# Attention and output-projection stage: row-maximum scaling and half of the second layer norm's statistics moved from the vector engine to the scalar engine, and weight-scale work moved earlier

A Trainium2 kernel in raw Bass, reviewed for correctness before it was run.

## The reference

~~~python
import numpy as np
import jax
import jax.numpy as jnp
def _softmax(x, axis=-1):
    return jax.nn.softmax(x, axis=axis)
def _gelu(x):
    return jax.nn.gelu(x, approximate=True)
def _silu(x):
    return jax.nn.silu(x)
def _sigmoid(x):
    return jax.nn.sigmoid(x)
def _layernorm(x, axis=-1, eps=1e-05):
    m = jnp.mean(x, axis=axis, keepdims=True)
    v = jnp.var(x, axis=axis, keepdims=True)
    return (x - m) / jnp.sqrt(v + eps)
def _scatter_add(tgt, idx, src, axis=0):
    return tgt.at[idx].add(src)
def _segment_sum(src, seg, n):
    return jax.ops.segment_sum(src, seg, n)
kernel_name = 'mk_flamingo_gated_d1_seqx_r2_ab2b24'
def setup_inputs(seed: int=0):
    np.random.seed(seed)
    _w = jnp.asarray
    def _rec_inputs():
        import jax
        import jax.numpy as jnp
        _rk = jax.random.key(seed)
        x = -0.0002928 + 1 * jax.random.normal(jax.random.fold_in(_rk, 1), (4, 1024, 512), jnp.float32)
        _lenS = 1024 - jax.random.randint(jax.random.fold_in(_rk, 7), (4,), 0, max(1, 1024 // 4) + 1, jnp.int32)
        _lenS2 = 1024 - jax.random.randint(jax.random.fold_in(_rk, 8), (4,), 0, max(1, 1024 // 4) + 1, jnp.int32)
        _ctx_1024P = jax.random.normal(jax.random.fold_in(_rk, 11), (4, 16, 512), jnp.float32)
        _ctx_1024c = jax.random.dirichlet(jax.random.fold_in(_rk, 511), 0.3 * jnp.ones((16,), jnp.float32), (4, 1024))
        _ctx_1024t = jnp.einsum('bsk,bkd->bsd', _ctx_1024c, _ctx_1024P)
        _ctx_1024t = _ctx_1024t * jax.lax.rsqrt(jnp.mean(jnp.square(_ctx_1024t)) + 1e-12) * 0.953939
        ctx_1024 = 4.13588e-05 + 0.999923 * (_ctx_1024t + 0.3 * jax.random.normal(jax.random.fold_in(_rk, 611), (4, 1024, 512), jnp.float32))
        _validS = jnp.arange(1024)[None, :] < _lenS[:, None]
        _validS2 = jnp.arange(1024)[None, :] < _lenS2[:, None]
        _causal = jnp.tril(jnp.ones((1024, 1024), dtype=bool))
        mask_BxS2_ik0 = jnp.where(jnp.broadcast_to(_validS2[:, :], (4, 1024)), 0, 1).astype(jnp.int32)
        _g = jax.random.normal(jax.random.fold_in(_rk, 9001), (2, 1), jnp.float32)
        _g = jnp.sign(_g) * jnp.maximum(jnp.abs(_g), 1.0) + (_g == 0) * 1.0
        g_xattn = _g[0]
        g_ffn = _g[1]
        return (x, ctx_1024, mask_BxS2_ik0, g_xattn, g_ffn)
    x, ctx_1024, mask_BxS2_ik0, g_xattn, g_ffn = _rec_inputs()
    def _L0_xattn_setup():
        import jax, jax.numpy as jnp
        import numpy as np
        import math
        D_MODEL = 512
        N_HEADS = 16
        D_K = D_MODEL // N_HEADS
        key = jax.random.key(seed)
        ks = jax.random.split(key, 12)
        B, SQ, SK = (4, 512, 1024)
        s = 1.0 / math.sqrt(D_MODEL)
        inp = {'query': jax.random.normal(ks[0], (B, SQ, D_MODEL), jnp.float32), 'key_value': jax.random.normal(ks[1], (B, SK, D_MODEL), jnp.float32), 'mask': jax.random.randint(ks[2], (B, SK), 0, 2, jnp.int32), 'Wq': jax.random.normal(ks[3], (D_MODEL, D_MODEL), jnp.float32) * s, 'bq': jnp.zeros((D_MODEL,), jnp.float32), 'Wk': jax.random.normal(ks[4], (D_MODEL, D_MODEL), jnp.float32) * s, 'bk': jnp.zeros((D_MODEL,), jnp.float32), 'Wv': jax.random.normal(ks[5], (D_MODEL, D_MODEL), jnp.float32) * s, 'bv': jnp.zeros((D_MODEL,), jnp.float32), 'Wo': jax.random.normal(ks[6], (D_MODEL, D_MODEL), jnp.float32) * s, 'bo': jnp.zeros((D_MODEL,), jnp.float32)}
        return inp
    _L0_xattn_all = _L0_xattn_setup()
    _L0_xattn_in = {k: v for k, v in _L0_xattn_all.items() if k in ('Wq', 'bq', 'Wk', 'bk', 'Wv', 'bv', 'Wo', 'bo')}
    del _L0_xattn_all
    def _L0_ffn_setup():
        import jax, jax.numpy as jnp
        import numpy as np
        QMIN, QMAX = (-128.0, 127.0)
        def _affine_quantize(x):
            amin, amax = (jnp.min(x), jnp.max(x))
            scale = jnp.maximum((amax - amin) / 255.0, 1e-08)
            zp = jnp.clip(jnp.round(-amin / scale) + QMIN, QMIN, QMAX)
            q = jnp.clip(jnp.round(x / scale) + zp, QMIN, QMAX)
            return (q, scale, zp)
        def _sym_quantize(w):
            scale = jnp.maximum(jnp.max(jnp.abs(w)) / 127.0, 1e-08)
            q = jnp.clip(jnp.round(w / scale), -127.0, 127.0)
            return (q, scale)
        def _qlinear(x, W, b):
            xq, sx, zx = _affine_quantize(x)
            wq, sw = _sym_quantize(W)
            acc = jnp.einsum('bsh,oh->bso', xq - zx, wq)
            return acc * (sx * sw) + b
        key = jax.random.key(seed)
        k1, k2, k3, k4, k5 = jax.random.split(key, 5)
        d, h = (512, 2048)
        x = jax.random.normal(k1, (4, 2048, d), dtype=jnp.float32)
        W1 = jax.random.normal(k2, (h, d), dtype=jnp.float32) * (1.0 / np.sqrt(d))
        b1 = jax.random.normal(k3, (h,), dtype=jnp.float32) * 0.02
        W2 = jax.random.normal(k4, (d, h), dtype=jnp.float32) * (1.0 / np.sqrt(h))
        b2 = jax.random.normal(k5, (d,), dtype=jnp.float32) * 0.02
        return {'x': x, 'W1': W1, 'b1': b1, 'W2': W2, 'b2': b2}
    _L0_ffn_all = _L0_ffn_setup()
    _L0_ffn_in = {k: v for k, v in _L0_ffn_all.items() if k in ('W1', 'b1', 'W2', 'b2')}
    del _L0_ffn_all
    return {'x': x, 'ctx_1024': ctx_1024, 'mask_BxS2_ik0': mask_BxS2_ik0, 'g_xattn': g_xattn, 'g_ffn': g_ffn, 'L0_xattn_Wq': _L0_xattn_in['Wq'], 'L0_xattn_bq': _L0_xattn_in['bq'], 'L0_xattn_Wk': _L0_xattn_in['Wk'], 'L0_xattn_bk': _L0_xattn_in['bk'], 'L0_xattn_Wv': _L0_xattn_in['Wv'], 'L0_xattn_bv': _L0_xattn_in['bv'], 'L0_xattn_Wo': _L0_xattn_in['Wo'], 'L0_xattn_bo': _L0_xattn_in['bo'], 'L0_ffn_W1': _L0_ffn_in['W1'], 'L0_ffn_b1': _L0_ffn_in['b1'], 'L0_ffn_W2': _L0_ffn_in['W2'], 'L0_ffn_b2': _L0_ffn_in['b2']}
def reference(x, ctx_1024, mask_BxS2_ik0, g_xattn, g_ffn, L0_xattn_Wq, L0_xattn_bq, L0_xattn_Wk, L0_xattn_bk, L0_xattn_Wv, L0_xattn_bv, L0_xattn_Wo, L0_xattn_bo, L0_ffn_W1, L0_ffn_b1, L0_ffn_W2, L0_ffn_b2):
    import jax
    import jax.numpy as jnp
    def _L0_xattn_ref(query, key_value, mask, Wq, bq, Wk, bk, Wv, bv, Wo, bo):
        import jax, jax.numpy as jnp
        import numpy as np
        import math
        D_MODEL = 512
        N_HEADS = 16
        D_K = D_MODEL // N_HEADS
        B, SQ, _ = query.shape
        SK = key_value.shape[1]
        scale = math.sqrt(D_K)
        def proj(x, W, b):
            y = jnp.einsum('bsd,ed->bse', x, W) + b
            return y.reshape(x.shape[0], x.shape[1], N_HEADS, D_K).transpose(0, 2, 1, 3)
        Q = proj(query, Wq, bq)
        K = proj(key_value, Wk, bk)
        V = proj(key_value, Wv, bv)
        scores = jnp.einsum('bhqd,bhkd->bhqk', Q, K) / scale
        m = mask[:, None, None, :] == 0
        scores = jnp.where(m, jnp.float32(-1000000000.0), scores)
        attn = jax.nn.softmax(scores, axis=-1)
        ctx = jnp.einsum('bhqk,bhkd->bhqd', attn, V)
        ctx = ctx.transpose(0, 2, 1, 3).reshape(B, SQ, D_MODEL)
        out = jnp.einsum('bsd,ed->bse', ctx, Wo) + bo
        return out
    def _L0_ffn_ref(x, W1, b1, W2, b2):
        import jax, jax.numpy as jnp
        import numpy as np
        QMIN, QMAX = (-128.0, 127.0)
        def _affine_quantize(x):
            amin, amax = (jnp.min(x), jnp.max(x))
            scale = jnp.maximum((amax - amin) / 255.0, 1e-08)
            zp = jnp.clip(jnp.round(-amin / scale) + QMIN, QMIN, QMAX)
            q = jnp.clip(jnp.round(x / scale) + zp, QMIN, QMAX)
            return (q, scale, zp)
        def _sym_quantize(w):
            scale = jnp.maximum(jnp.max(jnp.abs(w)) / 127.0, 1e-08)
            q = jnp.clip(jnp.round(w / scale), -127.0, 127.0)
            return (q, scale)
        def _qlinear(x, W, b):
            xq, sx, zx = _affine_quantize(x)
            wq, sw = _sym_quantize(W)
            acc = jnp.einsum('bsh,oh->bso', xq - zx, wq)
            return acc * (sx * sw) + b
        h = _qlinear(x, W1, b1)
        h = jax.nn.gelu(h, approximate=False)
        out = _qlinear(h, W2, b2)
        return out
    x = x + jnp.tanh(g_xattn[0]) * _L0_xattn_ref(_layernorm(x, axis=-1), ctx_1024, mask_BxS2_ik0, L0_xattn_Wq, L0_xattn_bq, L0_xattn_Wk, L0_xattn_bk, L0_xattn_Wv, L0_xattn_bv, L0_xattn_Wo, L0_xattn_bo)
    x = x + jnp.tanh(g_ffn[0]) * _L0_ffn_ref(_layernorm(x, axis=-1), L0_ffn_W1, L0_ffn_b1, L0_ffn_W2, L0_ffn_b2)
    return x
_drawn_inputs = setup_inputs
def setup_inputs(seed=0):
    import zlib
    import numpy as np
    out = dict(_drawn_inputs(seed))
    spreads = {'L0_xattn_bq': (0.0, 0.311),
     'L0_xattn_bk': (0.0, 0.8),
     'L0_xattn_bv': (0.0, 0.1),
     'L0_xattn_bo': (0.0, 0.1)}
    factors = {'L0_ffn_b1': 3.17, 'L0_ffn_b2': 3.939}
    for name, (base, spread) in spreads.items():
        noise = np.random.default_rng([zlib.crc32(name.encode()), seed]).standard_normal(out[name].shape)
        drawn = base * np.exp(spread * noise) if base else spread * noise
        out[name] = jnp.asarray(drawn.astype(out[name].dtype))
    for name, factor in factors.items():
        out[name] = (out[name] * factor).astype(out[name].dtype)
    return out
~~~

## The kernel before

This version passed the check below.

Parts that the change does not touch are left out, as marked.

~~~python
from contextlib import ExitStack
import concourse.bass as bass
from concourse import mybir
F32 = mybir.dt.float32
F16 = mybir.dt.float16
BF16 = mybir.dt.bfloat16
I32 = mybir.dt.int32
ALU = mybir.AluOpType
ACT = mybir.ActivationFunctionType
AX = mybir.AxisListType
RMAX = bass.bass_isa.ReduceOp.max
P = 128
B, S, D, H, DK, F = 4, 1024, 512, 16, 32, 2048
TOK = B * S
DC = D // P
FC = F // P
HALF = 512
GH = P // DK
GROUPS = B * H // GH
KT = S // P
KEPT = 8
TOPS = 19
XR = P - 3 * DK
W_UP = 64.0
EPS = 1e-5
SM_SCALE = float(DK) ** -0.5
MAX_ROW = 64.0
BIAS_ROWS = 6
BIAS_Q, BIAS_K = 32768.0, 28768.0
MAGIC = 12582912.0
# ... lines 31 to 35 left out
def stage_project(nc, d, k):
    with ExitStack() as ctx:
        sb = lambda n, s, t: ctx.enter_context(nc.sbuf_tensor(n, s, t))
        sem = lambda n: ctx.enter_context(nc.semaphore(n))
# ... lines 40 to 62 left out
        tp = [ctx.enter_context(nc.psum_tensor(f"xn_turned{i}", [P, HALF], F32)) for i in range(2)]
        RING = 6
        pj = [ctx.enter_context(nc.psum_tensor(f"proj{i}", [P, HALF], F32)) for i in range(RING)]
# ... lines 66 to 88 left out
        OUT = 12
        STORES = 8
        @block.sync
        def _(sp):
# ... lines 93 to 103 left out
            def store(b, s):
# ... lines 105 to 116 left out
                sp.dma_start(groups("QL")[:, :, cols], ql[:, s]).then_inc(stored[s], 16)
            weight = lambda i, name: sp.dma_start(raw[:, i], d[name].rearrange("(c p) e -> p c e", p=P)).then_inc(w_in[i], 16)
            weight(0, "WkT")
            sp.dma_start(c_in[:, 0], d["ctxT"][0].rearrange("(c p) t -> p c t", p=P)[:, :, 0:HALF]).then_inc(c_loaded[0], 16)
# ... lines 121 to 143 left out
        def _(pool):
# ... lines 145 to 192 left out
            for g in range(GROUPS // B):
# ... lines 194 to 197 left out
                pool.dma_start(d["key_rows"].rearrange("(b g) r s -> b r g s", b=B)[g][1 + BIAS_ROWS:XR],
                               k.q_rows[1 + BIAS_ROWS:XR]).then_inc(rows_out, 16)
            with pool.Fori(0, B - 1) as b:
                for s in range(2):
# ... lines 202 to 245 left out
        def _(act):
# ... lines 247 to 249 left out
            def deviation(n):
                act.wait_ge(aggr_done, 4 * (n + 1))
                act.wait_ge(rstd_ready, n + 1)
                nc.scalar.activation(std[:], mv[:, :, 1], ACT.Sqrt, bias=k.eps[:, 0:1]).then_inc(std_ready, 1)
            def chunk(b, s, last):
                n = 2 * b + s
                for e in range(4):
                    act.wait_ge(projected, OUT * (n + 2) + e + 1)
                    act.wait_ge(km_ready, 4 * n + e + 1)
                    nc.scalar.activation(kf[:, e], pj[e % RING][:], ACT.Identity, scale=1 / W_UP,
                                         bias=k.bk[:, e:e + 1]).then_inc(evacuated, 1)
                def high(c):
                    act.wait_ge(turned, DC * (n + 2) + c + 1)
# ... lines 263 to 265 left out
                for t in range(4):
                    act.wait_ge(projected, OUT * (n + 2) + 5 + t)
                    if t == 0:
                        act.wait_ge(stored[s], 16 * STORES * (b + 1))
                        if s == 1:
                            act.wait_ge(rows_out, 16 * 3 * B)
                    nc.scalar.activation(vf[:, s, t], pj[(4 + t) % RING][:], ACT.Copy, scale=1 / W_UP).then_inc(evacuated, 1)
                    if t == 0:
                        high(0)
# ... lines 275 to 278 left out
                for e in range(4):
                    act.wait_ge(projected, OUT * (n + 2) + 9 + e)
                    act.wait_ge(q_lo, 4 * n + e + 1)
                    nc.scalar.activation(qf[:, e], pj[(8 + e) % RING][:], ACT.Identity, scale=1 / W_UP,
                                         bias=k.bq[:, e:e + 1]).then_inc(evacuated, 1)
            for dst, src in ((k.bk, d["bk"]), (k.bq, d["bq"])):
                act.dma_start(dst[:], src.rearrange("(c p) -> p c", p=P), allow_slow_non_contiguous=True).then_inc(cols_in, 16)
            def high_weight(i):
                act.wait_ge(w_in[i], 16)
                nc.scalar.activation(k.wh[:, i], raw[:, i], ACT.Copy, scale=W_UP).then_inc(hi_done, 1)
            high_weight(0)
            act.wait_ge(c_loaded[0], 16)
# ... lines 291 to 301 left out
        def _(dve):
# ... lines 303 to 310 left out
            def layer_norm(b, s):
                n = 2 * b + s
                dve.wait_ge(x_loaded[s], 16 * (b + 1))
                for t in range(4):
                    nc.vector.bn_stats(stats[:, t], x_in[:, s, t]).then_inc(stats_done, 1)
                hold(dve, stats_done, 4 * (n + 1), dve_passed)
                for t in range(4):
                    nc.vector.bn_aggr(mv[:, t], stats[:, t]).then_inc(aggr_done, 1)
                dve.wait_ge(m_loaded[s], 16 * (b + 1))
                dve.wait_ge(km_ready, 4 * (n + 1))
                nc.vector.tensor_scalar(keep[:], m_in[:, s], 0, None, ALU.not_equal).then_inc(keep_ready, 1)
                dve.wait_ge(std_ready, n + 1)
                nc.vector.reciprocal(rstd[:], std[:]).then_inc(rstd_ready, 1)
                dve.wait_ge(rstd_ready, n + 2)
                dve.wait_ge(turned, DC * (n + 2))
                for t in range(4):
                    nc.vector.tensor_scalar(xn[:, t], x_in[:, s, t], mv[:, t, 0:1], rstd[:, t:t + 1],
                                            ALU.subtract, ALU.mult).then_inc(xn_ready, 1)
            def chunk(b, s, last):
                n = 2 * b + s
                dve.wait_ge(keep_ready, n + 3)
                dve.wait_ge(stored[s], 16 * STORES * (b + 1))
                for e in range(4):
                    dve.wait_ge(evacuated, OUT * (n + 1) + e + 1)
                    dve.wait_ge(k_lo, 4 * n + e + 1)
                    nc.vector.tensor_tensor(km[:, e], kf[:, e], keep[:], ALU.mult).then_inc(km_ready, 1)
                    dve.wait_ge(km_ready, 4 * (n + 1) + e + 1)
                    nc.vector.tensor_copy(kh[:, s, e], km[:, e]).then_inc(k_hi, 1)
# ... lines 339 to 352 left out
            def low_weight(i):
                dve.wait_ge(hi_done, i + 1)
                nc.vector.scalar_tensor_tensor(out=k.wl[:, i], in0=raw[:, i], scalar=W_UP, in1=k.wh[:, i],
                                               op0=ALU.mult, op1=ALU.subtract).then_inc(lo_done, 1)
            dve.wait_ge(mask_in, 16)
            nc.vector.tensor_scalar(row_keep, row_mask, 0, None, ALU.not_equal).then_inc(row_step, 1)
            dve.wait_ge(row_step, 1)
            nc.vector.tensor_reduce(any_kept[:], row_keep, AX.X, ALU.max).then_inc(row_step, 1)
            dve.wait_ge(row_step, 2)
            nc.vector.tensor_scalar(key_rows[:, 0], row_keep, MAX_ROW, any_kept[:, 0:1], ALU.mult, ALU.mult)
            nc.vector.tensor_scalar(row_keep, row_keep, BIAS_K, -BIAS_K, ALU.mult, ALU.add).then_inc(row_step, 1)
            dve.wait_ge(row_step, 3)
            nc.vector.tensor_scalar(key_rows[:, 1], row_keep, any_kept[:, 0:1], None, ALU.mult).then_inc(row_step, 1)
            low_weight(0)
            dve.wait_ge(first_ch_ready, 1)
# ... lines 368 to 378 left out
STACK_LOADS = 7 + GH
# ... lines 380 to 388 left out
def stage_attend(nc, d, k):
    with ExitStack() as ctx:
        out = OutputBuffers(nc, ctx, k)
        sb = lambda n, s, t: ctx.enter_context(nc.sbuf_tensor(n, s, t))
        sem = lambda n: ctx.enter_context(nc.semaphore(n))
        KP = KT // 2
        STEPS = 2 * KP
        SU = STEPS * GH
        MU = GH * S // P
        RING = 3
        NB = 3
        BLOCKS = HALF // DK
# ... lines 401 to 415 left out
        ring = [ctx.enter_context(nc.psum_tensor(f"ring{i}", [P, 2, HALF], F32)) for i in range(RING)]
        oacc = ctx.enter_context(nc.psum_tensor("o_acc", [P, HALF], F32))
        dacc = ctx.enter_context(nc.psum_tensor("sum_acc", [P, HALF], F32))
# ... lines 419 to 430 left out
        LOADS = STACK_LOADS + 1
        AHEAD = 26
        OWN = MU - AHEAD
        STEP = "SMVSMVSMSVM"
        TURN_OWN, TURN_NEXT = 2, 6
# ... lines 436 to 452 left out
        FULL = [u for s in range(STEPS) for u in units(s)]
        RINGED = [u for u in FULL if u[0] != "V"]
        PREPARE = [("M", i) for i in range(MU // 2)] + [("X", 0)] + [("M", i) for i in range(MU // 2, AHEAD)]
        FROM = -len(PREPARE) % RING
# ... lines 457 to 465 left out
        def _(sp):
# ... lines 467 to 476 left out
            def max_rows(t, buf, x):
                sp.wait_ge(xt_copied, 2 * t + x + 1)
                cols = slice(x * HALF, (x + 1) * HALF)
                for h in range(GH):
                    sp.dma_start(qs[buf][3 * DK:P, h, cols], xt[h * XR:(h + 1) * XR, cols]).then_inc(rows_landed[x], 16)
            def body(t, u, buf, first, prepare):
                if t + 2 < GROUPS:
                    load(t + 2, (buf + 2) % NB)
# ... lines 485 to 508 left out
        def _(pe):
            def after(kind, i, t):
                if kind == "S":
                    pe.wait_ge(exp_done, SU * (t + 1) + i + 1)
                elif kind == "M":
                    pe.wait_ge(max_done, MU * (t + 1) + i + 1)
                elif kind == "N":
                    pe.wait_ge(max_done, MU * t + i + 1)
                elif kind == "X":
                    pe.wait_ge(xt_copied, 2 * (t + 1) + i + 1)
# ... lines 519 to 527 left out
            def turn(slot, x, t):
                pe.wait_ge(e_ready, 2 * t + x + 1)
                for j in range(4):
                    for c in range(0, P, DK):
                        last = nc.tensor.matmul(ring[slot][c:c + DK, 0, j * P:(j + 1) * P], k.extra[:, 4 * x + j, c:c + DK], k.id16[:],
                                                tile_position=(0, c), start=True, stop=True)
                last.then_inc(x_turned, 1)
            def product(s, part, t, buf):
                hf, kp = divmod(s, KP)
# ... lines 537 to 547 left out
                else:
# ... lines 549 to 554 left out
                    last.then_inc(pv_done, 1)
            def body(t, u, buf, first, prepare):
                at = 0
                seen = [(kind, i, t - 1) for kind, i in (PREPARE if first else RINGED)[-RING:]]
# ... lines 559 to 594 left out
            for n, (kind, i) in enumerate(PREPARE):
                if n >= RING:
                    before, j = PREPARE[n - RING]
                    pe.wait_ge(max_done if before == "M" else xt_copied, j + 1)
                if kind == "M":
                    maximum((n + FROM) % RING, i, 0)
# ... lines 601 to 608 left out
        def _(pool):
            def body(t, u, buf, first, prepare):
                for i in range(SU):
                    s, h = divmod(i, GH)
                    pool.wait_ge(exp_done, SU * (t + 1) + i + 1)
                    nc.gpsimd.tensor_tensor(pair[:, s % 2, h], prob[:, s % 2, h, 0], prob[:, s % 2, h, 1], ALU.add).then_inc(pair_done, 1)
            out.weight_maximum(nc, pool)
            for i in range(2):
                pool.wait_ge(x_loaded[i], 16)
                add_output_bias(nc, k, i)
            steps(pool, body)
            out.gpsimd(nc, pool, k)
        @block.scalar
        def _(act):
            def copy_rows(slot, x, t):
                act.wait_ge(rows_landed[x], 16 * GH * (t + 1))
                act.wait_ge(x_turned, 2 * (t + 1) + x + 1)
                nc.scalar.copy(xt[:, x * HALF:(x + 1) * HALF], ring[slot][:, 0]).then_inc(xt_copied, 1)
            def take_out(hf, t):
                n = 2 * t + hf
                act.wait_ge(on_ready, n + 1)
                act.wait_ge(o_summed, n + 1)
                nc.scalar.copy(osum[:], oacc[:]).then_inc(o_taken, 1)
            def high(hf, t):
                n = 2 * t + hf
                bias = k.bv[:, t:t + 1]
                act.wait_ge(on_ready, n + 2)
                act.wait_ge(o_stored[hf], 32 * (t + 1))
                nc.scalar.activation(oh[:, hf], on[:], ACT.Identity, bias=bias).then_inc(oh_ready, 1)
            def body(t, u, buf, first, prepare):
                at = 0
                for kind, i in FULL:
                    if kind == "V" or (kind in "MX" and not prepare):
                        continue
                    slot = at % RING
                    at += 1
                    if kind == "S":
                        s, h = divmod(i, GH)
                        if h == 0:
                            act.wait_ge(pv_done, STEPS * (t + 1) + s + 1)
                        act.wait_ge(scores_done, SU * (t + 2) + i + 1)
                        nc.scalar.activation(prob[:, s % 2, h], ring[slot][:], ACT.Exp, scale=SM_SCALE).then_inc(exp_done, 1)
                        if (s, h) == (KP, 3):
                            take_out(0, t)
                        if (s, h) == (0, 3) and not first:
                            take_out(1, t - 1)
                        if (s, h) == (KP + 3, 0):
                            high(0, t)
                        if (s, h) == (3, 0) and not first:
                            high(1, t - 1)
                    elif kind in "XY":
                        copy_rows(slot, i, t + (kind == "X"))
            for s in range(2):
                out.load_w(act, d, 0, s)
            act.sem_inc(exp_done, SU)
            for x in range(2):
                act.sem_inc(rows_landed[x], 16 * GH)
            for n, (kind, i) in enumerate(PREPARE):
                if kind == "X":
                    copy_rows((n + FROM) % RING, i, 0)
            steps(act, body)
            take_out(1, GROUPS - 1)
            high(1, GROUPS - 1)
            out.scalar(nc, act, d, k)
        @block.vector
        def _(dve):
            def maximum(slot, i, t):
                half, at = divmod(i, MU // 2)
                dve.wait_ge(max_scored, MU * t + i + 1)
                nc.vector.tensor_reduce(mraw[:, i:i + 1], ring[slot][:], AX.XY, ALU.max).then_inc(max_done, 1)
                if at == MU // 2 - 1:
                    dve.wait_ge(max_done, MU * t + i + 1)
                    dve.wait_ge(x_turned, 2 * t + half + 1)
                    tiles = slice(half * KT // 2, (half + 1) * KT // 2)
                    ex = k.extra[:].rearrange("p q (h r) -> p h r q", r=XR)
                    nc.vector.tensor_scalar(ex[:, :, 0, tiles], mraw[:, half * MU // 2:(half + 1) * MU // 2].rearrange("p (h q) -> p h q", h=GH),
                                            -1 / MAX_ROW, None, ALU.mult).then_inc(e_ready, 1)
            def sums_out(hf, t):
                n = 2 * t + hf
                dve.wait_ge(pv_done, STEPS + 2 + STEPS * t + (hf + 1) * KP)
                nc.vector.transpose(sums[:].rearrange("p b j -> p (b j)"), dacc[:]).then_inc(sums_taken, 1)
            def invert(hf, t):
                n = 2 * t + hf
                dve.wait_ge(sums_taken, n + 1)
                nc.vector.reciprocal(some[:], sums[:, :, 0]).then_inc(some_ready, 1)
                dve.wait_ge(some_ready, n + 1)
                nc.vector.transpose(rec[:].rearrange("p (b j) -> p b j", j=DK),
                                    some[:].rearrange("p (b o) -> p b o", o=1).to_broadcast([P, BLOCKS, DK])).then_inc(rec_ready, 1)
            def normalize(hf, t):
                n = 2 * t + hf
                dve.wait_ge(rec_ready, n + 1)
                dve.wait_ge(o_taken, n + 1)
                dve.wait_ge(oh_ready, n)
                nc.vector.tensor_tensor(on[:], osum[:], rec[:], ALU.mult).then_inc(on_ready, 1)
            def low(hf, t):
                n = 2 * t + hf
                bias = k.bv[:, t:t + 1]
                dve.wait_ge(oh_ready, n + 1)
                nc.vector.scalar_tensor_tensor(out=ol[:, hf], in0=on[:], scalar=bias, in1=oh[:, hf],
                                               op0=ALU.add, op1=ALU.subtract).then_inc(ol_ready, 1)
            AFTER = {(1, 0): sums_out, (2, 0): invert, (2, 2): normalize, (3, 2): low}
            def body(t, u, buf, first, prepare):
                at = 0
                for s in range(STEPS):
                    m = 0
                    for kind, i in units(s):
                        if kind == "V":
                            continue
                        if kind in "MX" and not prepare:
                            m += kind == "M"
                        else:
                            slot = at % RING
                            at += 1
                            if kind == "N":
                                maximum(slot, i, t)
                            elif kind == "M":
                                maximum(slot, i, t + 1)
                            m += kind in "MN"
                        if kind in "MN" and (s % KP, m - 1) in AFTER:
                            piece = AFTER[s % KP, m - 1]
                            if s >= KP:
                                piece(0, t)
                            elif not first:
                                piece(1, t - 1)
            nc.vector.tensor_reduce(out.w_max[:], k.w_top[:], AX.X, ALU.max).then_inc(out.w_max_ready, 1)
            dve.sem_inc(x_turned, 2)
            dve.sem_inc(on_ready, 1)
            for hf in range(2):
                dve.sem_inc(o_stored[hf], 32)
            for n, (kind, i) in enumerate(PREPARE):
                if kind == "M":
                    maximum((n + FROM) % RING, i, 0)
            steps(dve, body)
            for piece in (sums_out, invert, normalize, low):
                piece(1, GROUPS - 1)
            out.vector(nc, dve, k, banks)
def load_x(eng, d, k, b, s, loaded):
    eng.dma_start(k.xb[s], d["x"][b].rearrange("(h t p) e -> h p t e", h=2, p=P)[s]).then_inc(loaded, 16)
def add_output_bias(nc, k, s):
    return nc.gpsimd.tensor_tensor(k.xb[s], k.xb[s], k.bo[:].rearrange("p (o e) -> p o e", o=1).to_broadcast([P, 4, D]), ALU.add)
class OutputBuffers:
    def __init__(self, nc, ctx, k):
        sb = lambda n, s, t: ctx.enter_context(nc.sbuf_tensor(n, s, t))
        sem = lambda n: ctx.enter_context(nc.semaphore(n))
        TILES = TOK // P
        self.oh, self.ol = k.wh[:, 0:GH // 2], k.wl[:, 0:GH // 2]
        self.w = sb("ffn_w_in", [P, 2, F], F32)
        self.w_max, self.w_all, self.w_inv = sb("w_max", [P, 2], F32), sb("w_max_all", [P, 2], F32), sb("w_inverse", [P, 2], F32)
        self.stats = sb("ln2_stats", [P, 4, 6], F32)
        self.mv = sb("ln2_mean_var", [P, TILES, 2], F32)
        self.ext = sb("x2_row_extrema", [P, 2, TILES], F32)
        self.std = sb("ln2_std", [P, TILES], F32)
        self.spare = sb("table_spare", [P, 1], F32)
        self.o_in, self.x_loaded, self.w_loaded = ([sem(f"{n}{i}") for i in range(2)] for n in ("o_loaded", "x_again_loaded", "ffn_w_loaded"))
        self.xb_ready, self.projected, self.x2_ready, self.x2_topped = sem("x_bias_ready"), sem("out_projected"), sem("x2_ready"), sem("x2_topped")
        self.stats_done, self.aggr_done, self.std_ready = sem("stats2_done"), sem("aggr2_done"), sem("std2_ready")
        self.w_max_ready, self.w_all_ready, self.w_step = sem("w_max_ready"), sem("w_max_all_ready"), sem("w_scale_step")
        self.w_inv_ready, self.w_clipped, self.w_rounded, self.w_done = sem("w_inverse_ready"), sem("w_clipped"), sem("w_rounded"), sem("w_integers_ready")
        self.end_step = sem("ln2_step")
    def load_o(self, sp, d, b, s):
        cols = slice(s * HALF, (s + 1) * HALF)
        groups = lambda name: d[name].rearrange("(b g) p t -> b p g t", g=GH)[b]
        sp.dma_start(self.oh[:, s], groups("OH")[:, :, cols]).then_inc(self.o_in[s], 16)
        sp.dma_start(self.ol[:, s], groups("OL")[:, :, cols]).then_inc(self.o_in[s], 16)
    def load_w(self, act, d, b, s):
        w = self.w[:, s] if s == 0 else self.w[:, s].rearrange("p (c e) -> p c e", e=D)
        act.dma_start(w, ffn_piece(d, b, s)).then_inc(self.w_loaded[s], 16)
    def sync(self, nc, sp, d, k, o_stored):
        for b in range(1, B):
            for s in range(2):
                n = 2 * b + s
                sp.wait_ge(o_stored[s], 32 * (GROUPS // B * (b + 1) + 1))
                sp.wait_ge(self.projected, 4 * (n + 1))
                self.load_o(sp, d, b, s)
                sp.wait_ge(self.x2_ready, 4 * (n + 1))
                load_x(sp, d, k, b, s, self.x_loaded[s])
    def weight_maximum(self, nc, pool):
        pool.wait_ge(self.w_max_ready, 1)
        nc.gpsimd.partition_all_reduce(self.w_all[:], self.w_max[:], P, bass.bass_isa.ReduceOp.max).then_inc(self.w_all_ready, 1)
    def gpsimd(self, nc, pool, k):
# ... lines 789 to 797 left out
        for s in range(2):
            clip_w(B - 1, s)
    def tensor(self, nc, pe, k, banks, free):
        pe.sem_inc(self.projected, 8)
        for b in range(B):
            for s in range(2):
                n = 2 * b + s
                pe.wait_ge(self.o_in[s], 32 * (b + 1))
                for t in range(4):
                    pe.wait_ge(self.x2_ready, 4 * n + t + 1)
                    if b == 0 and 4 * s + t in free:
                        pe.wait_ge(*free[4 * s + t])
# ... lines 810 to 815 left out
    def scalar(self, nc, act, d, k):
        out = k.w_int[:].rearrange("p i (b n) -> p i b n", b=B)
        nc.scalar.activation(self.spare[:], k.eps[:], ACT.Sqrt)
        act.wait_ge(self.w_inv_ready, 1)
        for b in range(B):
            for s in range(2):
                act.wait_ge(self.w_loaded[s], 16 * (b + 1))
                nc.scalar.activation(self.w[:, s], self.w[:, s], ACT.Identity, scale=self.w_inv[:, s:s + 1], bias=k.magic[:, 0:1]).then_inc(self.w_rounded, 1)
            for s in range(2):
                act.wait_ge(self.w_clipped, 2 * b + s + 1)
                nc.scalar.activation(out[:, s, b], self.w[:, s], ACT.Identity, bias=k.minus_magic[:, 0:1]).then_inc(self.w_done, 1)
                if b + 1 < B:
                    act.wait_ge(self.w_done, 2 * b + s + 1)
                    self.load_w(act, d, b + 1, s)
        act.wait_ge(self.aggr_done, TOK // P)
        nc.scalar.activation(self.std[:], self.mv[:, :, 1], ACT.Sqrt, bias=k.eps[:, 0:1]).then_inc(self.std_ready, 1)
        nc.scalar.activation(self.spare[:], k.eps[:], ACT.Gelu)
    def vector(self, nc, dve, k, banks):
        stats, mv, ext, std = self.stats, self.mv, self.ext, self.std
        dve.sem_inc(self.x2_ready, 8)
        dve.wait_ge(self.w_all_ready, 1)
        nc.vector.tensor_scalar(k.w_scale[:], self.w_all[:], 1 / 127.0, 1e-8, ALU.mult, ALU.max).then_inc(self.w_step, 1)
        dve.wait_ge(self.w_step, 1)
        nc.vector.reciprocal(self.w_inv[:], k.w_scale[:]).then_inc(self.w_inv_ready, 1)
        for n in range(2 * B):
            s = n % 2
            dve.wait_ge(self.xb_ready, n + 1)
            def residual(t):
                dve.wait_ge(self.projected, 4 * (n + 2) + t + 1)
                nc.vector.scalar_tensor_tensor(out=k.x2[:, 4 * n + t], in0=banks[4 * s + t], scalar=k.gate_up[:, 0:1],
                                               in1=k.xb[s][:, t], op0=ALU.mult, op1=ALU.add).then_inc(self.x2_ready, 1)
            def statistics(t):
                dve.wait_ge(self.x2_ready, 4 * (n + 2) + t + 1)
                if t == 0 and n > 0:
                    dve.wait_ge(self.aggr_done, 4 * n)
                nc.vector.bn_stats(stats[:, t], k.x2[:, 4 * n + t]).then_inc(self.stats_done, 1)
            def extrema(t, many):
                for m, op in enumerate((ALU.max, ALU.min)):
                    nc.vector.tensor_reduce(ext[:, m, 4 * n + t:4 * n + t + many], k.x2[:, 4 * n + t:4 * n + t + many], AX.X, op,
                                            negate=(m == 1)).then_inc(self.x2_topped, 1)
            if n < 2 * B - 1:
                for t in range(4):
                    residual(t)
                for t in range(4):
                    statistics(t)
                extrema(0, 4)
            else:
                for t in range(4):
                    residual(t)
                    statistics(t)
                    extrema(t, 1)
            dve.wait_ge(self.stats_done, 4 * (n + 1))
            for t in range(4):
                nc.vector.bn_aggr(mv[:, 4 * n + t], stats[:, t]).then_inc(self.aggr_done, 1)
        dve.wait_ge(self.std_ready, 1)
        nc.vector.reciprocal(k.rstd2[:], std[:]).then_inc(self.end_step, 1)
        dve.wait_ge(self.end_step, 1)
        nc.vector.scalar_tensor_tensor(out=k.shift2[:], in0=mv[:, :, 0], scalar=-1.0, in1=k.rstd2[:], op0=ALU.mult, op1=ALU.mult).then_inc(self.end_step, 1)
        dve.wait_ge(self.x2_topped, 2 * (2 * B - 1) + 8)
        for m in range(2):
            nc.vector.tensor_tensor(ext[:, m], ext[:, m], k.rstd2[:], ALU.mult).then_inc(self.end_step, 1)
        dve.wait_ge(self.end_step, 4)
        for m, op in enumerate((ALU.add, ALU.subtract)):
            nc.vector.tensor_tensor(k.top2[:, :, m], ext[:, m], k.shift2[:], op)
def stage_up(nc, d, k):
    with ExitStack() as ctx:
        sb = lambda n, s, t: ctx.enter_context(nc.sbuf_tensor(n, s, t))
        sem = lambda n: ctx.enter_context(nc.semaphore(n))
        TILES, TC = TOK // P, TOK // S
        PER = TILES // TC
        UNITS = TC * FC
        NG, NX, NQ = 8, 8, 2
# ... lines 888 to 893 left out
        RING = 4
        ring = [ctx.enter_context(nc.psum_tensor(f"hid{i}", [P, 2, HALF], F32)) for i in range(RING)]
# ... lines 896 to 903 left out
        FLOW = [("T", i) for i in range(PER)]
# ... lines 905 to 908 left out
        STORED = UNITS - KEPT
        gelu = lambda u: g[:, u % NG] if u < STORED else k.kept[:, u - STORED]
        RUNS = [(u, 4) for u in range(0, STORED, 4)] + [(u, 2) for u in range(STORED, UNITS - 2, 2)] + [(UNITS - 2, 1), (UNITS - 1, 1)]
# ... lines 912 to 922 left out
        def _(pool):
            def bias(c):
                x2 = k.x2[:, 4 * c:4 * (c + 1)]
                nc.gpsimd.tensor_tensor(x2, x2, k.b2[:].rearrange("p (o e) -> p o e", o=1).to_broadcast([P, 4, D]), ALU.add)
            def scale(i):
                if i - NX < PER:
                    pool.wait_ge(first_quantized, i - NX + 1)
                else:
                    pool.wait_ge(quantized, i - NX - PER + 1)
                nc.gpsimd.tensor_scalar(xs[:, i % NX], k.x2[:, i], coef[:, 0, i:i + 1], coef[:, 1, i:i + 1],
                                        ALU.mult, ALU.add).then_inc(scaled, 1)
            pool.wait_ge(coef_ready, 2)
            for i in range(1, PER, 2):
                nc.gpsimd.tensor_scalar(xs[:, i], k.x2[:, i], coef[:, 0, i:i + 1], coef[:, 1, i:i + 1], ALU.mult, ALU.add).then_inc(odd_scaled, 1)
            for i in range(PER, TILES):
                scale(i)
# ... lines 939 to 947 left out
                elif i % 4 == 3 and i > PER + 3:
                    pool.wait_ge(scaled, i - 4 - PER + 1)
                    bias((i - 4) // 4)
            pool.wait_ge(scaled, TILES - PER)
            bias(TILES // 4 - 1)
        @block.vector
        def _(dve):
            par.params(nc, dve, k, k.top2, k.w_scale[:, 0:1], turned, spread)
            nc.vector.tensor_scalar(coef[:, 0], k.rstd2[:], par.inv, None, ALU.mult).then_inc(coef_ready, 1)
            nc.vector.tensor_scalar(coef[:, 1], k.shift2[:], par.inv, None, ALU.mult).then_inc(coef_ready, 1)
            for i in range(PER):
                dve.wait_ge(odd_scaled if i % 2 else first_scaled, i // 2 + 1)
# ... lines 960 to 997 left out
        def _(act):
            def scale(i):
                nc.scalar.activation(xs[:, i], k.x2[:, i], ACT.Identity, scale=coef[:, 0, i:i + 1],
                                     bias=coef[:, 1, i:i + 1]).then_inc(first_scaled, 1)
            def take_off(i):
                if i < TILES:
                    act.wait_ge(rounded, i - PER + 1)
                    act.wait_ge(xq_turned, i - NQ + 1)
                    nc.scalar.activation(xq[:, i % NQ], xs[:, i % NX], ACT.Identity, bias=k.minus_magic[:, 0:1]).then_inc(quantized, 1)
            act.wait_ge(coef_ready, 2)
            for tiles in (0, 2):
                scale(tiles)
            tiles = 4
            for n, (kind, i) in enumerate(FLOW):
# ... lines 1012 to 1028 left out
                nc.scalar.activation(gelu(i), src[:].rearrange("p j t -> p (j t)"), ACT.Gelu,
                                     bias=k.b1[:, i % FC:i % FC + 1], scale=par.both).then_inc(gelu_done, 1)
class Params:
    def __init__(self, nc, ctx, name):
        sb = lambda n, s: ctx.enter_context(nc.sbuf_tensor(f"{name}_{n}", s, F32))
        self.top, self.all, self.par = sb("top", [P, 2]), sb("top_all", [P, 2]), sb("par", [P, 8])
        self.diag = ctx.enter_context(nc.sbuf_tensor(f"{name}_top_diagonal", [2, 2], F32))
        self.column = ctx.enter_context(nc.sbuf_tensor(f"{name}_top_column", [2, 1], F32))
        self.top_ready = ctx.enter_context(nc.semaphore(f"{name}_top_ready"))
        self.top_turned = ctx.enter_context(nc.semaphore(f"{name}_top_turned"))
        self.diag_ready = ctx.enter_context(nc.semaphore(f"{name}_top_diagonal_ready"))
        self.all_ready = ctx.enter_context(nc.semaphore(f"{name}_top_all_ready"))
        self.step = ctx.enter_context(nc.semaphore(f"{name}_params_step"))
# ... lines 1042 to 1047 left out
    def params(self, nc, dve, k, tops, w_scale, turned, spread):
# ... lines 1049 to 1056 left out
        chain(nc.vector.tensor_reduce(self.column[:], turned, AX.X, ALU.max))
        nc.vector.tensor_scalar(self.diag[:], k.id32[0:2, 0:2], self.column[:, 0:1], None, ALU.mult).then_inc(self.diag_ready, 1)
        dve.wait_ge(self.all_ready, 1)
        chain(nc.vector.tensor_copy(self.all[:], spread))
# ... lines 1061 to 1070 left out
def stage_down(nc, d, k):
    with ExitStack() as ctx:
        sb = lambda n, s, t: ctx.enter_context(nc.sbuf_tensor(n, s, t))
        sem = lambda n: ctx.enter_context(nc.semaphore(n))
        CH = 2 * B
        Q = 4
        NQ = FC // Q
        PIECES = CH * NQ
        NG = 4
# ... lines 1080 to 1083 left out
        banks = [ctx.enter_context(nc.psum_tensor(f"down{i}", [P, D], F32)) for i in range(8)]
        turned, spread = banks[6][0:2, 0:P], banks[7][:, 0:2]
        g_in = [sem(f"g_loaded{i}") for i in range(NG)]
        CHUNKS = [CH - 2, 0, 1, 2, CH - 1, 3, 4, 5]
        ORDER = [(n, q) for n in CHUNKS for q in ((2, 3, 0, 1) if n >= CH - 2 else range(NQ))]
        assert KEPT == 2 * Q
        LOADED = [o for o in ORDER if o[0] < CH - 2 or o[1] < NQ - 2]
# ... lines 1091 to 1101 left out
        def _(sp):
            for at, (n, q) in enumerate(LOADED):
                if at >= NG:
                    sp.wait_ge(quantized, ORDER.index(LOADED[at - NG]) + 1)
                sp.dma_start(g[:, at % NG], d["G"][n // 2].rearrange("m p t -> p m t")[:, q * Q:(q + 1) * Q, (n % 2) * HALF:(n % 2 + 1) * HALF]).then_inc(g_in[at % NG], 16)
            n = CHUNKS[-1]
            for t in range(4):
                sp.wait_ge(y_ready, 4 * (CH - 1) + t + 1)
                sp.dma_start(d["out"][n // 2].rearrange("(h t p) e -> h t p e", h=2, p=P)[n % 2][t], k.x2[:, 4 * n + t]).then_inc(last_stored, 16)
            sp.wait_ge(last_stored, 16 * 4)
        @block.gpsimd
        def _(pool):
            for c, n in enumerate(CHUNKS[:-1]):
                pool.wait_ge(y_ready, 4 * (c + 1))
                pool.dma_start(d["out"][n // 2].rearrange("(h t p) e -> h p t e", h=2, p=P)[n % 2], k.x2[:, 4 * n:4 * (n + 1)]).then_inc(y_stored, 16)
            pool.wait_ge(y_stored, 16 * (CH - 1))
        @block.vector
        def _(dve):
            par.params(nc, dve, k, k.toph, k.w_scale[:, 1:2], turned, spread)
            nc.vector.tensor_tensor(gs[:], par.both, k.gate[:, 1:2], ALU.mult).then_inc(gs_ready, 1)
            dve.wait_ge(gs_ready, 1)
            def clip(i):
                src, at = piece(i)
                if at is not None:
                    dve.wait_ge(g_in[at % NG], 16 * (at // NG + 1))
                nc.vector.tensor_scalar(src, src, par.inv, par.lo, ALU.mult, ALU.max).then_inc(clipped, 1)
            def round_off(i):
                src, _ = piece(i)
                dve.wait_ge(clipped, i + 1)
                nc.vector.tensor_scalar(src, src, par.hi, MAGIC, ALU.min, ALU.add).then_inc(rounded, 1)
            def finish(c, t):
# ... lines 1133 to 1135 left out
                nc.vector.scalar_tensor_tensor(out=tile, in0=banks[4 * (c % 2) + t][:], scalar=gs[:, 0:1],
                                               in1=tile, op0=ALU.mult, op1=ALU.add).then_inc(y_ready, 1)
            clip(0)
            for i in range(PIECES):
# ... lines 1140 to 1152 left out
        def _(act):
            for i in range(PIECES):
# ... lines 1155 to 1158 left out
                nc.scalar.activation(hq[:, c % 2, q * Q:(q + 1) * Q], piece(i)[0], ACT.Identity,
                                     bias=k.minus_magic[:, 0:1]).then_inc(quantized, 1)
        @block.tensor
        def _(pe):
# ... lines 1163 to 1174 left out
def build(nc, d):
# ... lines 1176 to 1178 left out
    with ExitStack() as ctx:
        sb = lambda n, s, t: ctx.enter_context(nc.sbuf_tensor(n, s, t))
# ... lines 1181 to 1193 left out
        with ExitStack() as attention:
            sa = lambda n, s, t: attention.enter_context(nc.sbuf_tensor(n, s, t))
# ... lines 1196 to 1198 left out
            with ExitStack() as inner:
                si = lambda n, s, t: inner.enter_context(nc.sbuf_tensor(n, s, t))
# ... lines 1201 to 1214 left out
_SCRATCH = {"QH": ((GROUPS, P, S), F16), "QL": ((GROUPS, P, S), F16), "KH": ((GROUPS, P, S), F16), "KL": ((GROUPS, P, S), F16),
            "V": ((GROUPS, P, KT, P), F32), "key_rows": ((GROUPS, XR, S), F16), "OH": ((GROUPS, P, S), F16),
            "OL": ((GROUPS, P, S), F16), "G": ((TOK // S, FC, P, S), F32)}
def kernel(**inputs):
# ... lines 1219 to 1231 left out
    for name, v in layout.items():
        arrays[f"in_{name}"] = np.ascontiguousarray(v)
        d[name] = nc.dram_tensor(f"in_{name}", v.shape, mybir.dt.from_np(v.dtype), kind="ExternalInput").ap()
    for name, (shape, dt) in _SCRATCH.items():
        d[name] = nc.dram_tensor(f"scratch_{name}", shape, dt, kind="Internal").ap()
    d["out"] = nc.dram_tensor("out", (B, S, D), F32, kind="ExternalOutput").ap()
# ... lines 1238 to 1241 left out
~~~

## The change

The change takes load off the vector engine. The scaling of the row maxima by -1/MAX_ROW becomes a scalar-engine step, `minus_max`. Mean and variance of the first two token tiles in every chunk come from scalar-engine Copy and Square passes with `accum_out`, while the vector engine keeps `bn_stats` and `bn_aggr` for the other two. The first FFN weight loads and the weight-scale arithmetic move into the attention loop at group 2, and the `x2_ready` credits are given at the start, so the tail after attention is shorter.

~~~diff
--- before.py
+++ after.py
@@ -623,8 +623,15 @@
             def copy_rows(slot, x, t):
                 act.wait_ge(rows_landed[x], 16 * GH * (t + 1))
                 act.wait_ge(x_turned, 2 * (t + 1) + x + 1)
                 nc.scalar.copy(xt[:, x * HALF:(x + 1) * HALF], ring[slot][:, 0]).then_inc(xt_copied, 1)
+            def minus_max(half, t):
+                act.wait_ge(max_done, MU * t + (half + 1) * MU // 2)
+                act.wait_ge(x_turned, 2 * t + half + 1)
+                tiles = slice(half * KT // 2, (half + 1) * KT // 2)
+                ex = k.extra[:].rearrange("p q (h r) -> p h r q", r=XR)
+                nc.scalar.activation(ex[:, :, 0, tiles], mraw[:, half * MU // 2:(half + 1) * MU // 2].rearrange("p (h q) -> p h q", h=GH),
+                                     ACT.Copy, scale=-1 / MAX_ROW).then_inc(e_ready, 1)
             def take_out(hf, t):
                 n = 2 * t + hf
                 act.wait_ge(on_ready, n + 1)
                 act.wait_ge(o_summed, n + 1)
@@ -645,10 +652,16 @@
                     if kind == "S":
                         s, h = divmod(i, GH)
                         if h == 0:
                             act.wait_ge(pv_done, STEPS * (t + 1) + s + 1)
+                        if t == 2 and s < 2 and h == 1:
+                            out.load_w(act, d, 0, s)
                         act.wait_ge(scores_done, SU * (t + 2) + i + 1)
                         nc.scalar.activation(prob[:, s % 2, h], ring[slot][:], ACT.Exp, scale=SM_SCALE).then_inc(exp_done, 1)
+                        if (s, h) == (TURN_OWN - 1, 3):
+                            minus_max(1, t)
+                        if (s, h) == (TURN_NEXT - 1, 3) and prepare:
+                            minus_max(0, t + 1)
                         if (s, h) == (KP, 3):
                             take_out(0, t)
                         if (s, h) == (0, 3) and not first:
                             take_out(1, t - 1)
@@ -657,15 +670,14 @@
                         if (s, h) == (3, 0) and not first:
                             high(1, t - 1)
                     elif kind in "XY":
                         copy_rows(slot, i, t + (kind == "X"))
-            for s in range(2):
-                out.load_w(act, d, 0, s)
             act.sem_inc(exp_done, SU)
             for x in range(2):
                 act.sem_inc(rows_landed[x], 16 * GH)
             for n, (kind, i) in enumerate(PREPARE):
                 if kind == "X":
+                    minus_max(i, 0)
                     copy_rows((n + FROM) % RING, i, 0)
             steps(act, body)
             take_out(1, GROUPS - 1)
             high(1, GROUPS - 1)
@@ -674,16 +686,11 @@
         def _(dve):
             def maximum(slot, i, t):
                 half, at = divmod(i, MU // 2)
                 dve.wait_ge(max_scored, MU * t + i + 1)
+                if at == 0 and t > 0:
+                    dve.wait_ge(e_ready, 2 * t + half - 1)
                 nc.vector.tensor_reduce(mraw[:, i:i + 1], ring[slot][:], AX.XY, ALU.max).then_inc(max_done, 1)
-                if at == MU // 2 - 1:
-                    dve.wait_ge(max_done, MU * t + i + 1)
-                    dve.wait_ge(x_turned, 2 * t + half + 1)
-                    tiles = slice(half * KT // 2, (half + 1) * KT // 2)
-                    ex = k.extra[:].rearrange("p q (h r) -> p h r q", r=XR)
-                    nc.vector.tensor_scalar(ex[:, :, 0, tiles], mraw[:, half * MU // 2:(half + 1) * MU // 2].rearrange("p (h q) -> p h q", h=GH),
-                                            -1 / MAX_ROW, None, ALU.mult).then_inc(e_ready, 1)
             def sums_out(hf, t):
                 n = 2 * t + hf
                 dve.wait_ge(pv_done, STEPS + 2 + STEPS * t + (hf + 1) * KP)
                 nc.vector.transpose(sums[:].rearrange("p b j -> p (b j)"), dacc[:]).then_inc(sums_taken, 1)
@@ -708,8 +715,10 @@
                                                op0=ALU.add, op1=ALU.subtract).then_inc(ol_ready, 1)
             AFTER = {(1, 0): sums_out, (2, 0): invert, (2, 2): normalize, (3, 2): low}
             def body(t, u, buf, first, prepare):
                 at = 0
+                if t == 2:
+                    out.weight_scales(nc, dve, k)
                 for s in range(STEPS):
                     m = 0
                     for kind, i in units(s):
                         if kind == "V":
@@ -730,8 +739,9 @@
                                 piece(0, t)
                             elif not first:
                                 piece(1, t - 1)
             nc.vector.tensor_reduce(out.w_max[:], k.w_top[:], AX.X, ALU.max).then_inc(out.w_max_ready, 1)
+            dve.sem_inc(out.x2_ready, 8)
             dve.sem_inc(x_turned, 2)
             dve.sem_inc(on_ready, 1)
             for hf in range(2):
                 dve.sem_inc(o_stored[hf], 32)
@@ -764,8 +774,11 @@
         self.stats_done, self.aggr_done, self.std_ready = sem("stats2_done"), sem("aggr2_done"), sem("std2_ready")
         self.w_max_ready, self.w_all_ready, self.w_step = sem("w_max_ready"), sem("w_max_all_ready"), sem("w_scale_step")
         self.w_inv_ready, self.w_clipped, self.w_rounded, self.w_done = sem("w_inverse_ready"), sem("w_clipped"), sem("w_rounded"), sem("w_integers_ready")
         self.end_step = sem("ln2_step")
+        self.sums = sb("ln2_sums", [P, TILES], F32)
+        self.through = ctx.enter_context(nc.sbuf_tensor("ln2_passed_through", [P, 2, D], BF16))
+        self.summed, self.mean_ready, self.squared = sem("ln2_summed"), sem("ln2_mean_ready"), sem("ln2_squared")
     def load_o(self, sp, d, b, s):
         cols = slice(s * HALF, (s + 1) * HALF)
         groups = lambda name: d[name].rearrange("(b g) p t -> b p g t", g=GH)[b]
         sp.dma_start(self.oh[:, s], groups("OH")[:, :, cols]).then_inc(self.o_in[s], 16)
@@ -826,18 +839,36 @@
                 nc.scalar.activation(out[:, s, b], self.w[:, s], ACT.Identity, bias=k.minus_magic[:, 0:1]).then_inc(self.w_done, 1)
                 if b + 1 < B:
                     act.wait_ge(self.w_done, 2 * b + s + 1)
                     self.load_w(act, d, b + 1, s)
-        act.wait_ge(self.aggr_done, TOK // P)
-        nc.scalar.activation(self.std[:], self.mv[:, :, 1], ACT.Sqrt, bias=k.eps[:, 0:1]).then_inc(self.std_ready, 1)
+            for s in range(2):
+                self.first_statistics(nc, act, k, 2 * b + s)
+        var = lambda t: self.mv[:].rearrange("p (n t) m -> p n t m", t=4)[:, :, t:t + 2, 1]
+        std = lambda t: self.std[:].rearrange("p (n t) -> p n t", t=4)[:, :, t:t + 2]
+        act.wait_ge(self.squared, TOK // P // 2)
+        nc.scalar.activation(std(0), var(0), ACT.Sqrt, scale=1.0 / D, bias=k.eps[:, 0:1]).then_inc(self.std_ready, 1)
+        act.wait_ge(self.aggr_done, TOK // P // 2)
+        nc.scalar.activation(std(2), var(2), ACT.Sqrt, bias=k.eps[:, 0:1]).then_inc(self.std_ready, 1)
         nc.scalar.activation(self.spare[:], k.eps[:], ACT.Gelu)
-    def vector(self, nc, dve, k, banks):
-        stats, mv, ext, std = self.stats, self.mv, self.ext, self.std
-        dve.sem_inc(self.x2_ready, 8)
+    def first_statistics(self, nc, act, k, n):
+        for t in range(2):
+            act.wait_ge(self.x2_ready, 4 * (n + 2) + t + 1)
+            act.wait_ge(self.squared, 2 * n)
+            nc.scalar.activation(self.through[:, t], k.x2[:, 4 * n + t], ACT.Copy, accum_out=self.sums[:, 4 * n + t:4 * n + t + 1]).then_inc(self.summed, 1)
+        for t in range(2):
+            act.wait_ge(self.summed, 2 * n + t + 1)
+            nc.scalar.activation(self.mv[:, 4 * n + t, 0:1], self.sums[:, 4 * n + t:4 * n + t + 1], ACT.Copy, scale=1.0 / D).then_inc(self.mean_ready, 1)
+        for t in range(2):
+            act.wait_ge(self.mean_ready, 2 * n + t + 1)
+            nc.scalar.activation(self.through[:, t], k.x2[:, 4 * n + t], ACT.Square, scale=-1.0, bias=self.mv[:, 4 * n + t, 0:1],
+                                 accum_out=self.mv[:, 4 * n + t, 1:2]).then_inc(self.squared, 1)
+    def weight_scales(self, nc, dve, k):
         dve.wait_ge(self.w_all_ready, 1)
         nc.vector.tensor_scalar(k.w_scale[:], self.w_all[:], 1 / 127.0, 1e-8, ALU.mult, ALU.max).then_inc(self.w_step, 1)
         dve.wait_ge(self.w_step, 1)
         nc.vector.reciprocal(self.w_inv[:], k.w_scale[:]).then_inc(self.w_inv_ready, 1)
+    def vector(self, nc, dve, k, banks):
+        stats, mv, ext, std = self.stats, self.mv, self.ext, self.std
         for n in range(2 * B):
             s = n % 2
             dve.wait_ge(self.xb_ready, n + 1)
             def residual(t):
@@ -845,30 +876,35 @@
                 nc.vector.scalar_tensor_tensor(out=k.x2[:, 4 * n + t], in0=banks[4 * s + t], scalar=k.gate_up[:, 0:1],
                                                in1=k.xb[s][:, t], op0=ALU.mult, op1=ALU.add).then_inc(self.x2_ready, 1)
             def statistics(t):
                 dve.wait_ge(self.x2_ready, 4 * (n + 2) + t + 1)
-                if t == 0 and n > 0:
-                    dve.wait_ge(self.aggr_done, 4 * n)
+                if t == 2 and n > 0:
+                    dve.wait_ge(self.aggr_done, 2 * n)
                 nc.vector.bn_stats(stats[:, t], k.x2[:, 4 * n + t]).then_inc(self.stats_done, 1)
             def extrema(t, many):
                 for m, op in enumerate((ALU.max, ALU.min)):
                     nc.vector.tensor_reduce(ext[:, m, 4 * n + t:4 * n + t + many], k.x2[:, 4 * n + t:4 * n + t + many], AX.X, op,
                                             negate=(m == 1)).then_inc(self.x2_topped, 1)
+            def aggregate():
+                dve.wait_ge(self.stats_done, 2 * (n + 1))
+                for t in range(2, 4):
+                    nc.vector.bn_aggr(mv[:, 4 * n + t], stats[:, t]).then_inc(self.aggr_done, 1)
             if n < 2 * B - 1:
                 for t in range(4):
                     residual(t)
-                for t in range(4):
+                for t in range(2, 4):
                     statistics(t)
                 extrema(0, 4)
+                aggregate()
             else:
                 for t in range(4):
                     residual(t)
-                    statistics(t)
+                    if t >= 2:
+                        statistics(t)
+                    if t == 3:
+                        aggregate()
                     extrema(t, 1)
-            dve.wait_ge(self.stats_done, 4 * (n + 1))
-            for t in range(4):
-                nc.vector.bn_aggr(mv[:, 4 * n + t], stats[:, t]).then_inc(self.aggr_done, 1)
-        dve.wait_ge(self.std_ready, 1)
+        dve.wait_ge(self.std_ready, 2)
         nc.vector.reciprocal(k.rstd2[:], std[:]).then_inc(self.end_step, 1)
         dve.wait_ge(self.end_step, 1)
         nc.vector.scalar_tensor_tensor(out=k.shift2[:], in0=mv[:, :, 0], scalar=-1.0, in1=k.rstd2[:], op0=ALU.mult, op1=ALU.mult).then_inc(self.end_step, 1)
         dve.wait_ge(self.x2_topped, 2 * (2 * B - 1) + 8)
~~~

## The check

The check is the build for the chip, then a run in the instruction-level simulator with its race detector on. The run must end, and the outputs must be finite and agree with the reference within bounds. The ways it can end:

A. it passes
B. a data race: two accesses to the same memory (SBUF, PSUM or DRAM) that nothing orders, a PSUM bank conflict among them
C. a semaphore race: a wait that different increments can meet, or an increment or clear that is not ordered with a wait and can change what the wait sees
D. deadlock or hang: instructions wait on each other for ever, whether the build finds the cycle, the simulator stops, or the run times out
E. NaN or inf turns up in an output or on the way
F. wrong values: finite, but they differ from the reference by more than the check allows
G. a read of memory that was never written or still holds another tile's data, or an access out of bounds
H. the build refuses the kernel: no space, an operand or instruction that the hardware rules do not allow, or a check of the builder such as low-precision accumulation
I. the chip stops the program with an error

## The review, before the run

Constants: GROUPS=16, STEPS=8, SU=MU=32, AHEAD=26, OWN=6, 2*B=8 chunks of 4 tiles.

**mraw, k.extra and e_ready.**
- `minus_max(half, t)` waits for `max_done >= 32t + 16(half+1)`, so its 16 columns have landed.
- It is the (2t+half+1)-th increment of `e_ready`, which is the value `turn` waits for.
- Reuse of `mraw`: `maximum` at `at == 0` waits for `2 * t + half - 1`, which is exactly `minus_max(half, t-1)`.
- Reuse of `k.extra`: `x_turned >= 2t+half+1` is the turn of the same half one group before. At t=0 the seed of 2 covers it.

**Deadlock in the loop.** Taking units in `STEP` order, row maximum i=31 sits at the second M of step 1, and i=15 of the next group at the second M of step 5. Both precede the exp at h=3 after which the scalar engine waits. Preparation calls `minus_max(0, 0)` before the first `copy_rows`, and the last group skips only the next-group call. No cycle found.

**Weight load and scales.** `t == 2` needs a Python integer; `if t + 2 < GROUPS` in the sync engine's body already relies on that. `w_all_ready` comes from Pool before its steps, so the vector engine's wait at t=2 is met. `w_inv_ready` still counts 1.

**x2_ready seeded early.** Waits with the offset of 8 still match. The tensor engine may now start projecting before the vector engine ends its last attention pieces. PSUM reuse then rests on `free` and the engine's own waits, which are in omitted lines. This is a secondary doubt.

**Scalar-engine statistics.**
- `x2_ready >= 4(n+2)+t+1` matches 8 seeds plus 4n+t+1 residuals.
- `through` is reused after `squared >= 2n`. `sums` and the mean are each waited for by `summed` and `mean_ready`.
- Totals are 16 for `squared`, 16 for `aggr_done` and 2 for `std_ready`, and all waits agree.
- (mean-x)² summed, then `scale=1.0 / D` under Sqrt, is the right variance. The accumulators are fp32; only the discarded output is bf16.
- `mv` columns are disjoint between the two engines.

**Vector-engine statistics.** `stats_done` and `aggr_done` now advance by 2 per chunk, and the waits `2 * (n + 1)` and `2 * n` follow. `x2_topped` still ends at 14+8=22.

**Reads of x2 in extrema.** `extrema` has no wait of its own. It relied on the `x2_ready` wait inside `statistics`.
- Chunks 0 to 6: `statistics(2)` and `statistics(3)` still run first. The latter waits for `4(n+2)+4`, which covers all four residuals. Safe.
- Chunk 7: the loop is `residual(t)`, `if t >= 2: statistics(t)`, then `extrema(t, 1)`. For t=0, `residual(0)` writes `k.x2[:, 28]` and the next vector instruction is the `tensor_reduce` over `k.x2[:, 28:29]`. The needed `x2_ready >= 37` is never waited for.
- For t=1 the same holds on tile 29, where 38 is needed. The only wait between is on `projected`, ahead of the write.
- For t=2 and 3 `statistics` still waits.

Queue order does not close this. The Trainium skill's "VectorE: DVE Perf Modes" page says a same-engine read after write on this engine needs a semaphore and that the drain is not a visibility fence. The kernel follows that elsewhere: `dve.wait_ge(some_ready, n + 1)`, `dve.wait_ge(row_step, 1)`, and the wait in `statistics` itself. A race detector should report the write in `residual` against the read in `extrema`.

**Space.** About 2.1 KiB more per partition. It probably fits, but the total is not visible.

Least trust: the last-chunk branch of `OutputBuffers.vector`, tiles 0 and 1.

A 7%, B 82%, C 2%, D 2%, E 1%, F 1%, G 1%, H 4%, I 0%.

Forecast: B

## The result

The version failed with a data race.

~~~text
RaceCondition: Single-core race (core 0)
READ(x2) without proper synchronization with prior op WRITE(x2) which is DVE instruction #1071, but this READ is only synchronized with DVE instructions through #1066.
Prior Instruction I-18637 : DVE TensorScalarPtr wait:S[out_projected]>=37 out=[dt.float32@x2_set+14336:[[16384, 128], [1, 512]]] in=[dt.float32@ring2_set:[[1024, 128], [1, 512]], dt.float32@gate_up_set:[[1, 128], [1, 1]], dt.float32@ctxT_lo_set:[[2048, 128], [1, 512]]] op0=AluOpType.mult reverse0=False op1=AluOpType.add reverse1=False apply_transpose=False is_tensor_scalar_addr=False is_scalar_tensor_tensor=True is_tensor_tensor_scan=False negate_second_output=False  update:S[x2_ready]++1
Current Instruction I-18638 : DVE TensorReduce out=[dt.float32@x2_row_extrema_set+28:[[64, 128], [1, 1]]] in=[dt.float32@x2_set+14336:[[16384, 128], [512, 1], [1, 512]]] op=AluOpType.max axis=AxisListType.X negate=False  update:S[x2_topped]++1
~~~

## The repair

A later version passed the same check. Against the failing version:

~~~diff
--- before.py
+++ after.py
@@ -875,18 +875,19 @@
                 dve.wait_ge(self.projected, 4 * (n + 2) + t + 1)
                 nc.vector.scalar_tensor_tensor(out=k.x2[:, 4 * n + t], in0=banks[4 * s + t], scalar=k.gate_up[:, 0:1],
                                                in1=k.xb[s][:, t], op0=ALU.mult, op1=ALU.add).then_inc(self.x2_ready, 1)
             def statistics(t):
                 dve.wait_ge(self.x2_ready, 4 * (n + 2) + t + 1)
                 if t == 2 and n > 0:
                     dve.wait_ge(self.aggr_done, 2 * n)
                 nc.vector.bn_stats(stats[:, t], k.x2[:, 4 * n + t]).then_inc(self.stats_done, 1)
             def extrema(t, many):
+                dve.wait_ge(self.x2_ready, 4 * (n + 2) + t + many)
                 for m, op in enumerate((ALU.max, ALU.min)):
                     nc.vector.tensor_reduce(ext[:, m, 4 * n + t:4 * n + t + many], k.x2[:, 4 * n + t:4 * n + t + many], AX.X, op,
                                             negate=(m == 1)).then_inc(self.x2_topped, 1)
             def aggregate():
                 dve.wait_ge(self.stats_done, 2 * (n + 1))
                 for t in range(2, 4):
                     nc.vector.bn_aggr(mv[:, 4 * n + t], stats[:, t]).then_inc(self.aggr_done, 1)
             if n < 2 * B - 1:
                 for t in range(4):
~~~

## Why

**The fault.** It lies in the last-chunk branch of `OutputBuffers.vector`. The change replaces

`statistics(t)`

with

`if t >= 2:` / `statistics(t)`

and leaves `extrema(t, 1)` running for every t. `extrema` had no wait of its own. What ordered its read of `k.x2` after the write in `residual` was the first line of `statistics`: `dve.wait_ge(self.x2_ready, 4 * (n + 2) + t + 1)`. For t=0 and t=1 that call is gone and the wait went with it.

**The message.**
- The write is at element offset 14336 of `x2_set`. With 512 elements per tile this is tile 28, which is `4 * n + t` for n=7, t=0.
- Its wait, `S[out_projected]>=37`, is `4 * (n + 2) + t + 1` for the same n and t.
- The read covers the same row and writes `x2_row_extrema_set+28` with op max, so it is the first `tensor_reduce` of `extrema(0, 1)`.
- The write increments `x2_ready` from 36 (8 seeded and 28 from chunks 0 to 6) to 37. Nothing on the vector engine waits for 37 before the read.

**The numbers 1066 and 1071 fit the code.** Count back from `residual(0)` of chunk 7 as #1071. The two `bn_aggr` of chunk 6 are #1070 and #1069, its min and max reductions are #1068 and #1067, and `bn_stats` of its tile t=3 is #1066. The latest wait on the vector engine's own work is the one in `aggregate`, `dve.wait_ge(self.stats_done, 2 * (n + 1))`, which is 14 at n=6. It covers exactly through that `bn_stats`.

**Why the other chunks are clean.** In chunks 0 to 6, `statistics(2)` and `statistics(3)` precede `extrema(0, 4)`, and the second waits for `4 * (n + 2) + 4`, which covers all four residuals. In chunk 7 the calls for t=2 and t=3 still come before their `extrema`. The version before the change called `statistics(t)` for every t, so it had the wait everywhere.

**The repair.** It is one line in `extrema`: `dve.wait_ge(self.x2_ready, 4 * (n + 2) + t + many)`. At n=7 it asks for 37 at t=0 and 38 at t=1, the values that the two residuals produce. After the 8 seeded at the start, `residual` is the only shown code that adds to the semaphore, in tile order, so reaching 37 means that tile 28's write has completed. This cures the fault, because the read is now held by the producer's completion. In chunks 0 to 6 the line asks for `4 * (n + 2) + 4`, and in chunk 7 for 39 and 40 at t=2 and t=3. `statistics` has already waited for those values, so there the line changes nothing.

**What is not settled.** The message names only tile 28. By the same reading tile 29 (t=1) was exposed as well, but no run shows it alone. The repaired version passed with everything else unchanged, so the new scalar-engine statistics code, `minus_max`, the earlier weight scales and the early seed of `x2_ready` needed no mending; the move of the statistics matters here only because it made the call of `statistics` conditional.

## On a chip

Possibly: the Trainium skill's "VectorE: DVE Perf Modes" page measured stale reads between consecutive Vector instructions with no semaphore, so the max reduction could take stale elements and distort the quantization range built from `ext`. The page's measured cases are a `[P,1]` statistic used as a scalar operand and a read of a tile's tail, and nothing shown measures a 512-column reduction that starts at the row's first column, so the size of the harm is open. The page also says that one intervening Vector instruction removed the effect it measured, which suggests that the min reduction, one instruction later, would read the finished row; that too is not measured for this case.

## The review in hindsight

The review was right, and it named the exact line and tile. The deciding step was to ask what orders each reader once a neighbouring call is made conditional: "`extrema` has no wait of its own. It relied on the `x2_ready` wait inside `statistics`."

It then treated the two branches separately. It showed that chunks 0 to 6 keep the wait through `statistics(3)`, and that chunk 7 loses it at t=0 and t=1. Its number, 37 on `x2_ready` for tile 28, agrees with the offset 14336 in the message. It also refused to take queue order on one engine as a substitute for a semaphore.

## What to carry to other kernels

When a change makes a helper conditional or moves its work to another engine, list the waits inside that helper and find which later instructions relied on them. Check each branch and trip separately, because a batched branch may keep the wait through another tile while the tile-by-tile branch loses it. On the vector engine a read of what an earlier instruction of the same engine wrote needs, between the two, a wait that covers the write's completion or an explicit drain. Putting that wait in the function that reads keeps it when a neighbouring call is removed.
